# A change to a kernel

A Trainium2 kernel in raw Bass for eight cores. Each change is traced through the code before it is run; then its result is given, and at the end why.

## The inputs

From the reference program:

~~~python
kernel_name = 'mk_seq_preln_d1_jaxref_1024_ed2715'
def setup_inputs(seed: int = 0):
    np.random.seed(seed)
    _w = jnp.asarray
    def _L0_attn_setup():
        import jax, jax.numpy as jnp
        import numpy as np
        B, S, E, H = (2, 2048, 1024, 16)
        D = E // H
        key = jax.random.key(seed)
        ks = jax.random.split(key, 8)
        hidden_states = jax.random.normal(ks[0], (B, S, E), dtype=jnp.float32)
        Wq = jax.random.normal(ks[1], (E, E), dtype=jnp.float32) * 0.02
        Wk = jax.random.normal(ks[2], (E, E), dtype=jnp.float32) * 0.02
        Wv = jax.random.normal(ks[3], (E, E), dtype=jnp.float32) * 0.02
        bq = jnp.zeros((E,), jnp.float32)
        bk = jnp.zeros((E,), jnp.float32)
        bv = jnp.zeros((E,), jnp.float32)
        eye = jnp.eye(E, dtype=jnp.float32)
        Wfq = eye + jax.random.normal(ks[4], (E, E), dtype=jnp.float32) * 0.02
        Wfk = eye + jax.random.normal(ks[5], (E, E), dtype=jnp.float32) * 0.02
        bfq = jnp.zeros((E,), jnp.float32)
        bfk = jnp.zeros((E,), jnp.float32)
        return dict(hidden_states=hidden_states, Wq=Wq, bq=bq, Wk=Wk, bk=bk, Wv=Wv, bv=bv, Wfq=Wfq, bfq=bfq, Wfk=Wfk, bfk=bfk)
    _L0_attn_in = _L0_attn_setup()
    def _L0_ffn_setup():
        import jax, jax.numpy as jnp
        import numpy as np
        HIDDEN = 1024
        INNER = 4096
        def _weight_quant(w):
            scale = 1.0 / jnp.clip(jnp.mean(jnp.abs(w)), 1e-05)
            wq = jnp.clip(jnp.round(w * scale), -1.0, 1.0) / scale
            return w + jax.lax.stop_gradient(wq - w)
        def _act_quant(x):
            scale = 127.0 / jnp.clip(jnp.max(jnp.abs(x), axis=-1, keepdims=True), 1e-05)
            xq = jnp.clip(jnp.round(x * scale), -128.0, 127.0) / scale
            return x + jax.lax.stop_gradient(xq - x)
        def _bitlinear(x, w):
            return jnp.einsum('bsi,oi->bso', _act_quant(x), _weight_quant(w))
        key = jax.random.key(seed)
        k0, k1, k2, k3 = jax.random.split(key, 4)
        x = jax.random.normal(k0, (4, 2048, HIDDEN), dtype=jnp.float32)
        w_gate = jax.random.normal(k1, (INNER, HIDDEN), dtype=jnp.float32) / np.sqrt(HIDDEN)
        w_up = jax.random.normal(k2, (INNER, HIDDEN), dtype=jnp.float32) / np.sqrt(HIDDEN)
        w_down = jax.random.normal(k3, (HIDDEN, INNER), dtype=jnp.float32) / np.sqrt(INNER)
        return {'x': x, 'w_gate': w_gate, 'w_up': w_up, 'w_down': w_down}
    _L0_ffn_in = _L0_ffn_setup()
    _d = {
        "L0_attn_hidden_states": _L0_attn_in["hidden_states"],
        "L0_attn_Wq": _L0_attn_in["Wq"],
        "L0_attn_bq": _L0_attn_in["bq"],
        "L0_attn_Wk": _L0_attn_in["Wk"],
        "L0_attn_bk": _L0_attn_in["bk"],
        "L0_attn_Wv": _L0_attn_in["Wv"],
        "L0_attn_bv": _L0_attn_in["bv"],
        "L0_attn_Wfq": _L0_attn_in["Wfq"],
        "L0_attn_bfq": _L0_attn_in["bfq"],
        "L0_attn_Wfk": _L0_attn_in["Wfk"],
        "L0_attn_bfk": _L0_attn_in["bfk"],
        "L0_ffn_w_gate": _L0_ffn_in["w_gate"],
        "L0_ffn_w_up": _L0_ffn_in["w_up"],
        "L0_ffn_w_down": _L0_ffn_in["w_down"],
    }
    _x0 = _d["L0_attn_hidden_states"]
    _d["L0_attn_hidden_states"] = jax.random.normal(jax.random.fold_in(jax.random.key(seed), 1), (4, 4096, 1024), dtype=_x0.dtype)
    del _x0
    return _d
~~~

## The kernel

This version passes the check below. Parts that the changes do not touch are left out, as marked.

~~~python
import numpy as np
import ml_dtypes
import concourse.bass as bass
import concourse.mybir as mybir
from concourse.bass_utils import run_bass_kernel_spmd
from contextlib import ExitStack
F32 = mybir.dt.float32
F16 = mybir.dt.float16
BF16 = mybir.dt.bfloat16
I32 = mybir.dt.int32
F8 = mybir.dt.float8e4
AX = mybir.AxisListType.X
ALU = mybir.AluOpType
ACTF = mybir.ActivationFunctionType
bfd = ml_dtypes.bfloat16
D = 1024
CH = D // 128
DI = 4096
NPAIR = 8
PSTR = 130
EPS = 1e-5
TQ = 16
TKV = 32
NQ = TQ * 128
ROUND32 = 12582912.0
ROUND16 = 1536.0
DEFER = 5
NE = 8
NWST = 4
NWF = 3
NP1 = 10
NRET = 3
NPRE = 3
LAG = 3
NXF = 6
PAIR0 = 2
NPT = 3
FIRST_D = (4, 4)
class Token:
    def __init__(self, name):
        self.name = name
        self.sem = None
        self.val = None
class Program:
    COUNT = {"tensor": "cPE", "vector": "cDV", "scalar": "cAC",
             "gpsimd": "cGP"}
    def __init__(self):
        self.lists = {"tensor": [], "vector": [], "scalar": [], "sync": [],
                      "gpsimd": []}
        self.tokens = {}
        self.count = {}
    def at(self, *name):
        if name not in self.tokens:
            self.tokens[name] = Token(name)
        return self.tokens[name]
    def put(self, eng, fn, after=(), done=None, sem=None):
        by = 16 if sem else 1
        sem = sem or (self.COUNT[eng] if done else None)
        if sem:
            self.count[sem] = self.count.get(sem, 0) + by
        if done:
            tok = self.at(*done)
            assert tok.val is None, done
            tok.sem, tok.val = sem, self.count[sem]
        self.lists[eng].append((fn, tuple(a for a in after if a), sem, by))
    def run(self, eng, e, sems):
        seen = {}
        for fn, after, sem, by in self.lists[eng]:
# ... lines 69 to 82 left out
def build_nc():
    nc = bass.Bass("TRN2", target_bir_lowering=False,
                   dynamic_dma_scratch_size=1024)
    P = Program()
    at = P.at
    def ext(name, shape, dt=F32):
        return nc.dram_tensor(name, shape, dt, kind="ExternalInput")
# ... lines 90 to 96 left out
    y_out = nc.dram_tensor("y", [NQ, D], F32, kind="ExternalOutput")
    s_eq = nc.dram_tensor("s_eq", [TQ * D, 128], BF16, kind="Internal")
    s_hq = nc.dram_tensor("s_hq", [2 * DI, 128], BF16, kind="Internal")
    top = [1152]
    def region(size):
        top[0] += size
        assert top[0] <= 229344, top[0]
        return top[0] - size
    def sb(name, n, dt, off):
        return nc.alloc_sbuf_tensor_at(name, [128, n], dt, offset=off)
# ... lines 107 to 114 left out
    identb = sb("identb", 128, BF16, rSM)
# ... lines 116 to 151 left out
    hqs = sb("hqs", DI, BF16, rLG)
# ... lines 153 to 157 left out
    NEQ = len(eqs)
# ... lines 159 to 180 left out
    def hqT_at(t, c):
        if t % 3 < 2:
            b = (hqTa, hqTb)[t % 3]
        else:
            b, c = (hqTc, hqTd)[c // 16], c % 16
        return b, c * 128
    def hqT_half(t, k):
        b, o = hqT_at(t, 16 * k)
        return b[:, o:o + 2048]
    def wd_q(r, c):
        return wd8[:, r * 16 * D:(r + 1) * 16 * D].rearrange(
            "p (j i) -> p j i", i=D)[:, :, 512 * c:512 * c + 512]
    def wsum(k):
        return wsm[:, k * 8192:(k + 1) * 8192].rearrange(
            "p (j i) -> p j i", i=512)
    MORD = (3, 5, 4, 2, 1, 7, 6)
    M_L = {1: (0, 0), 2: (1, 0), 3: (0, 0), 4: (1, 1), 5: (0, 1), 6: (1, 0),
           7: (0, 1)}
    M_R = {1: wsum(0), 2: wd_q(0, 0), 3: wsum(1), 4: wsum(2), 5: wd_q(1, 1),
           6: wd_q(0, 1), 7: wd_q(1, 0)}
    M_W = {1: ("ws", 0, 7), 2: None, 3: ("ws", 1, 7), 4: ("ws", 2, 7),
           5: None, 6: ("ws", 3, 7), 7: ("ws", 4, 7)}
    M_E = {1: 3, 2: 2, 3: None, 4: None, 5: 1, 6: 5, 7: 4}
    M_C = {1: [(0, 0, 1), (1, 1, 1)], 2: [(1, 0, 1), (1, 1, -1)],
           3: [(0, 1, 1), (1, 1, 1)], 4: [(0, 0, 1), (1, 0, 1)],
           5: [(0, 0, -1), (0, 1, 1)], 6: [(1, 1, 1)], 7: [(0, 0, 1)]}
    M_LAST = {}
# ... lines 208 to 210 left out
    def y_done(t, h):
        if t < 2 * PAIR0:
            return at("y", t, h)
        return at("yp", t // 2, M_LAST[t % 2, h], t % 2, h)
    def hqT_free(t):
        if t < 2 * PAIR0:
            return at("down", t, 1)
        return at("M", t // 2, MORD[-1])
    def down_at(t):
        if t == TQ:
            return [("P", TQ // 2 - 1, MORD)]
        if t < 2 * PAIR0 + 2:
            return [("D", k) for k in
                    {4: (1,), 5: (2, 3)}.get(t, ())]
        p = t // 2 - 1
        n = 4 if t < TQ - 2 else 2
        return [("P", p, MORD[n:] if t % 2 else MORD[:n])]
    def xf(t, a=0, b=D):
        s = t % NXF
        r = xr if s < 4 else xr2
        s = s % 4
        return r[:, s * D + a:s * D + b]
    def xT_of(i):
        return xTs[i if i < NE else (i - NE) % 5]
    def vraw(i):
        return vra[:, i * D:(i + 1) * D] if i < 4 else vrb[i - 4][...]
    sems = {}
    st = ExitStack()
    ps = st.enter_context(nc.psum_tensor("ps", [128, 4096], F32))
    AB = [ps[:, 0:1024], ps[:, 1024:2048]]
    G = [ps[:, 0:512], ps[:, 512:1024]]
    U = [ps[:, 1024:1536], ps[:, 1536:2048]]
    T = ps[:, 2048:2560]
    Tb, Th = T.bitcast(BF16), T.bitcast(F16)
    KB = [ps[:, 2560:3072], ps[:, 3072:3584], ps[:, 3584:4096]]
    def pe(fn, after=(), done=None):
        P.put("tensor", fn, after, done)
    def dv(fn, after=(), done=None):
        P.put("vector", fn, after, done)
    def ac(fn, after=(), done=None):
        P.put("scalar", fn, after, done)
    def gp(fn, after=(), done=None):
        P.put("gpsimd", fn, after, done)
    def sp(sem, out, in_, after=(), done=None):
        P.put("sync", lambda e: e.dma_start(out, in_), after, done, sem)
    def spt(sem, out, in_, after=(), done=None):
        P.put("sync", lambda e: e.dma_start(out, in_, transpose=True), after,
              done, sem)
    def acd(sem, out, in_, after=(), done=None):
        P.put("scalar", lambda e: e.dma_start(out, in_), after, done, sem)
    chunks = []
    wnat3 = wnat[...].rearrange("p (j d) -> p j d", d=D)
    def rows(name, j, dst):
        return (name, j, w_in[name].ap()[j * 128:(j + 1) * 128, :],
                lambda s: s, dst[:, j * D:(j + 1) * D])
    def block(b, h):
        return ("wk", 2 * b + h,
                w_in["wk"].ap()[h * 512:(h + 1) * 512,
                                b * 256:(b + 1) * 256]
                .rearrange("(j p) c -> p j c", p=128),
                lambda s: s.rearrange("p (j c) -> p j c", c=256),
                wnat3[:, 4 * h:4 * h + 4, b * 256:(b + 1) * 256])
    chunks += [rows("wvT", j, wv) for j in range(CH)]
    chunks += [rows("wfkT", j, wfT) for j in range(CH)]
    chunks += [block(b, h) for b in range(4) for h in range(2)]
    for j in range(CH):
        chunks += [rows("wq", j, wnat), rows("wfqT", j, wfT)]
    NV = 24
    chunk_id = {(c[0], c[1]): n for n, c in enumerate(chunks)}
    def cast_of(name, j):
        return at("cast", chunk_id[name, j])
    def slot_of(n):
        return stage[:, (n % 8) * D:(n % 8 + 1) * D]
    def load_chunk(n):
        name, j, src, view, _ = chunks[n]
        sp(f"dS{n % 8}", view(slot_of(n)), src,
           [at("cast", n - 8) if n >= 8 else None], ("chunk", n))
    def on_dve(n):
        return n >= 8 and (n % 2 == 0 if n < NV else n % 4 != 3)
    def cast_chunk(n, engs="va"):
        name, j, _, view, o_ = chunks[n]
        if ("v" if on_dve(n) else "a") not in engs:
            return
        i_ = view(slot_of(n))
        after = [at("chunk", n)]
        if n >= NV:
            after.append(at("BK"))
        if on_dve(n):
            dv(lambda e: e.tensor_copy(o_, i_), after, ("cast", n))
        else:
            ac(lambda e: e.activation(o_, i_, ACTF.Copy, bias=0.0, scale=1.0),
               after, ("cast", n))
    WI = [wg_in, wu_in, wd_in]
    def unit_src(w, u):
        if w < 2:
            c, h = u // 2, u % 2
            return WI[w].ap()[c * 128:(c + 1) * 128, h * 2048:(h + 1) * 2048]
        return wd_in.ap()[u * 256:(u + 1) * 256, :].rearrange(
            "(c p) i -> p c i", p=128)
    def unit_dst(w, u):
        return (wg8, wu8, wd8)[w][:, u * 2048:(u + 1) * 2048]
    kept = list(range(16 - NRET, 16))
    rest = list(range(16 - NRET))
    units = [(1, 1, u) for u in rest + kept] + [(1, 0, u) for u in rest]
    units += [(2, 1, u) for u in kept] + [(1, 0, u) for u in kept]
    own = [(2, 1, u) for u in rest] + [(2, 0, u) for u in kept + rest]
    for u in range(NP1):
        own[4 * u + 3:4 * u + 3] = [(1, 2, u)]
    units += own
    NA = len(units)
    units += [(1, 2, u) for u in range(NP1, 16)]
    units += [(2, 2, u) for u in kept + rest]
    unit_id = {k: n for n, k in enumerate(units)}
    cq_slot = {5 + m: m for m in range(9)}
    slot_len = [4 + (4 if i >= NE else 0) +
                (4 if i in cq_slot or TQ <= i < TKV - DEFER else 0)
                for i in range(TKV - 2)]
    slot_units = {i: [] for i in range(TKV)}
    for n in range(NPRE, NA):
        want = sum(slot_len[:4]) + (n + 1 - NPRE) * sum(slot_len[4:]) / (
            NA - NPRE)
        slot_units[next(i for i in range(TKV - 2) if sum(
            slot_len[:i + 1]) >= want - 1e-6)].append(n)
    unit_slot = {n: i for i, l in slot_units.items() for n in l}
    wslot_of, k = [], 0
    for n, (ps_, w, u) in enumerate(units):
        if w < 2 and u in kept:
            wslot_of.append(None)
# ... lines 339 to 343 left out
    before = {}
    for n, s in enumerate(wslot_of):
# ... lines 346 to 348 left out
        before[n] = at("unit", earlier[-1]) if earlier else None
    last_x = max(m for m in range(len(units)) if wslot_of[m] == NWST - 1)
    def wslot(n):
        s = wslot_of[n]
        if s is None:
            k = units[n][2] - 16 + NRET
            return keep[units[n][1]][:, k * 2048:(k + 1) * 2048]
        return wst[:, s * 2048:(s + 1) * 2048]
    ready = {0: [at("CQ", 8)], 1: [at("cast", len(chunks) - 1),
                                   at("cast", len(chunks) - 2)]}
    def unit_load(n, put=None):
        ps_, w, u = units[n]
        dst = wslot(n)
        if w == 2:
            dst = dst.rearrange("p (c i) -> p c i", i=D)
        if w == 2 and ps_ == 2 and u in kept:
            return
        if wslot_of[n] is None:
            if ps_ == 1:
                (put or sp)(f"dR{w}{u}", dst, unit_src(w, u), ready[w], ("wld", n))
            return
        (put or sp)(f"dW{wslot_of[n]}", dst, unit_src(w, u), [before[n]],
                    ("wld", n))
    def unit_gp(n):
        ps_, w, u = units[n]
        if ps_ == 2:
            b = wslot(n)
            gp(lambda e: e.tensor_scalar(
                b, b, msum[:, 4 + w:5 + w], ROUND32, op0=ALU.mult,
                op1=ALU.add),
                [at("unit", unit_id[1, w, u]) if u in kept else
                 at("wld", n), at("scale", w)], ("usc", n))
# ... lines 381 to 404 left out
    def mean_dv1(w):
        dv(lambda e: e.reduce_sum(msum[:, w:w + 1],
                                  absc[:, 16 * w:16 * w + 16], axis=AX),
           [at("unit", unit_id[1, w, 15])], ("msum", w))
    def mean_pe(w, tfree):
        pe(lambda e: e.matmul(T[:, 0:1], ones[...], msum[:, w:w + 1],
                              start=True, stop=True),
           [at("msum", w), tfree], ("MN", w))
    def mean_dv2(w):
        dv(lambda e: e.tensor_scalar(
            msum[:, 12 + w:13 + w], T[:, 0:1], 1.0 / (D * DI), EPS,
            op0=ALU.mult, op1=ALU.max), [at("MN", w)], ("mean", w))
        dv(lambda e: e.reciprocal(msum[:, 4 + w:5 + w],
                                  msum[:, 12 + w:13 + w]),
           [at("mean", w)], ("scale", w))
        f = 1.0 / 127.0 if w < 2 else 1.0
        dv(lambda e: e.tensor_scalar(
            msum[:, 8 + w:9 + w], msum[:, 12 + w:13 + w], f, None,
            op0=ALU.mult), [at("mean", w)], ("deq", w))
# ... lines 424 to 431 left out
    def xsrc(i):
        t, src = (i, x_oth) if i < TQ else (i - TQ, x_own)
        return src.ap()[t * 128:(t + 1) * 128, :]
# ... lines 435 to 438 left out
    item_bank = {}
    def item(key, lhs, rhs, after, done, freed, bank=None):
        b = item_no[0] % 2 if bank is None else bank
        item_no[0] += 1
# ... lines 443 to 453 left out
    def w_rhs(w):
        return lambda c, h: w[:, c * D + 512 * h:c * D + 512 * h + 512]
    def x_lhs(i):
        x = xT_of(i)
        return lambda c: x[:, c * 128:c * 128 + 128]
    def bank4(i):
        return ps[:, 1024 * i:1024 * i + 512].bitcast(BF16)
    def pe_xt4(i):
        for c in range(CH):
            pe(lambda e, c=c: e.transpose(
                bank4(i)[:, c * 128:(c + 1) * 128],
                xh[:, c * 128:(c + 1) * 128], identb[...]),
               [at("XH", i), at("ids")] if c == 0 else (),
               ("XT", i) if c == CH - 1 else None)
    def pe_v4(i, j):
        for h in range(2):
            pe(lambda e, h=h: e.matmul(
                ps[:, 1024 * i + 512 * h:1024 * i + 512 * h + 512],
                xT_of(i)[:, j * 128:j * 128 + 128],
                wv[:, j * D + 512 * h:j * D + 512 * h + 512],
                start=(j == 0), stop=(j == CH - 1)),
               [at("XTe", i), cast_of("wvT", j)] if h == 0 else (),
               ("V", i) if h == 1 and j == CH - 1 else None)
# ... lines 477 to 486 left out
    def brep_lhs(k):
        return lambda c: brep[:, k * D + c * 128:k * D + c * 128 + 128]
    t_free = [at("VR", 2)]
    def pe_xt(i):
        for c in range(CH):
            pe(lambda e, c=c: e.transpose(
                Tb[:, c * 128:(c + 1) * 128], xh[:, c * 128:(c + 1) * 128],
                identb[...]),
               [at("XH", i), at("ids"), t_free[0]] if c == 0 else (),
               ("XT", i) if c == CH - 1 else None)
        t_free[0] = at("XTe", i)
    def pe_kv(i):
        s = i % 2
        for pr in range(NPAIR):
            o = KB[pr // 3][:, PSTR * (pr % 3):PSTR * (pr % 3) + 129]
            pe(lambda e, pr=pr, o=o: e.matmul(
                o, ek[:, s * D + pr * 128:s * D + pr * 128 + 128],
                vst[:, s * 1040 + pr * PSTR:s * 1040 + pr * PSTR + 129],
                start=(i == 0 and pr % 3 == 0),
                stop=(i == TKV - 1 and pr in (2, 5, 7))),
               [at("VC", i), at("VR", 2), at("VR", 3)] if pr == 0 else (),
               ("KV", i) if pr == NPAIR - 1 else None)
    def pe_k(i):
        item(("K", i), x_lhs(i), w_rhs(wck),
             [at("XTe", i), at("CKe", 7), at("CKe", 6)], ("K", i),
             at("TK", i))
    def pe_v(i):
        item(("V", i), x_lhs(i), w_rhs(wv),
             [at("XTe", i)], ("V", i), at("VR" if i < NE else "VC", i))
    def pe_q(t, bank=None):
        item(("Q", t), x_lhs(TQ + t), w_rhs(wcq), [at("CQe", 7)], ("Q", t),
             at("TQ", t), bank)
    def pe_cq(m):
        if m < 8:
            item(("CQ", m), lambda c: wnat[:, c * D + m * 128:
                                           c * D + m * 128 + 128],
                 w_rhs(wfT), [cast_of("wq", 7), cast_of("wfqT", 7)],
                 ("CQ", m), at("CQe", m))
        else:
            item(("CQ", 8), brep_lhs(1), w_rhs(wfT), [at("brep", 1)],
                 ("CQ", 8), at("CQe", 8))
# ... lines 528 to 542 left out
    for i in range(TKV):
# ... lines 544 to 551 left out
        if i in mean_at:
            mean_pe(mean_at[i], t_free[0])
            t_free[0] = at("mean", mean_at[i])
        if i == TKV - 1:
            pe_q(late_q[0])
# ... lines 557 to 564 left out
    pe_q(late_q[1])
    def pe_ctx(t, part, bank, free):
        prs = range(3 * part, min(3 * part + 3, NPAIR))
        for k, pr in enumerate(prs):
            pe(lambda e, k=k, pr=pr: e.matmul(
                bank[:, PSTR * k:PSTR * k + PSTR],
                eld[t % 2][:, pr * 128:pr * 128 + 128],
                kvs[:, pr * PSTR:pr * PSTR + PSTR],
                start=(k == 0), stop=(pr in (2, 5, 7))),
               [at("eld", t), at("kvs", 0), at("kvs", 2), free]
               if k == 0 else (),
               ("ctx", t, part) if pr in (2, 5, 7) else None)
    def pe_at(t):
        for c in range(CH):
            pe(lambda e, c=c: e.transpose(
                Th[:, c * 128:(c + 1) * 128], aq16[:, c * 128:(c + 1) * 128],
                identh[...]),
               [at("aq16", t), t_free[0]] if c == 0 else (),
               ("AT", t) if c == CH - 1 else None)
        t_free[0] = at("aqT", t)
    def pe_down(t, h):
        for c in range(32):
            b, o = hqT_at(t, c)
            pe(lambda e, c=c, b=b, o=o: e.matmul(
                KB[1 + h], b[:, o:o + 128],
                wd8[:, c * D + 512 * h:c * D + 512 * h + 512],
                start=(c == 0), stop=(c == 31)),
               [at("hqT", t, c // 16), at("unit", unit_id[2, 2, c // 2]),
                at("y", t - 1, h) if t else at("cm", LAG + 1, 1 + h)],
               ("down", t, h) if c == 31 else None)
    m_free = [at("y", 2 * PAIR0 - 1, 0), at("y", 2 * PAIR0 - 1, 1)]
    m_bank, m_no = {}, [0]
    def pe_m(p, m):
        k = m_no[0] % 2
        m_no[0] += 1
        m_bank[p, m] = KB[1 + k]
        a, r = M_L[m]
        l_ = hqT_half(2 * p + a, r)
        ts = (2 * p, 2 * p + 1) if m in (4, 2, 1, 7, 6) else (2 * p,)
        after = [m_free[k]] + [at("hqT", t, h) for t in ts for h in range(2)]
        after.append(at(*M_W[m]) if p == PAIR0 and M_W[m] else None)
        after.append(at("e", p, M_E[m], 1) if M_E[m] else None)
        for c in range(16):
            pe(lambda e, c=c: e.matmul(
                KB[1 + k], l_[:, c * 128:c * 128 + 128], M_R[m][:, c, :],
                start=(c == 0), stop=(c == 15)),
               after if c == 0 else (), ("M", p, m) if c == 15 else None)
        a, h, _ = M_C[m][-1]
        m_free[k] = at("yp", p, m, a, h)
    def pe_downs(t):
        for d in down_at(t):
            if d[0] == "D":
                pe_down(d[1], 0)
                pe_down(d[1], 1)
            else:
                for m in d[2]:
                    pe_m(d[1], m)
    for p in range(3):
        pe_ctx(0, p, KB[p], None)
    pe_q(late_q[2])
    pe_q(late_q[3], 0)
    pe_q(late_q[4], 1)
    pe_at(0)
    gfree = {0: [at("TQ", late_q[3])], 1: [at("TQ", late_q[3])]}
    ufree = {0: [at("TQ", late_q[4])], 1: [at("TQ", late_q[4])]}
    def hqe(t, g):
        return ("hqT", t, g // 2) if g % 2 else ("hqe", t, g)
    def pe_hqt(t, g):
        for c in range(CH):
            o = g * D + c * 128
            pe(lambda e, c=c, o=o: e.transpose(
                Tb[:, c * 128:(c + 1) * 128], hqs[:, o:o + 128], identb[...]),
               [at("hq", t, g), t_free[0]] if c == 0 else (),
               ("HT", t, g) if c == CH - 1 else None)
        t_free[0] = at(*hqe(t, g))
    def pe_half(t, oc, out, w8, after, done):
        a = aqT[:, (t % 2) * D:(t % 2 + 1) * D]
        for c in range(CH):
            pe(lambda e, c=c: e.matmul(
                out, a[:, c * 128:c * 128 + 128],
                w8[:, c * DI + 512 * oc:c * DI + 512 * oc + 512],
                start=(c == 0), stop=(c == CH - 1)),
               after if c == 0 else (), done if c == CH - 1 else None)
    WL = max(unit_id[2, w, u] for w in range(2) for u in range(16))
    def ctx_bank(t, part):
        return KB[part] if t <= LAG + 1 else (KB[0], T, KB[0])[part]
    for t in range(TQ):
        if 0 < t <= LAG:
            for k in range(3):
                pe_ctx(t + 1, k, KB[k], at("cm", t, 2) if k == 0 else None)
        for oc in range(8):
            b = oc % 2
            pe_half(t, oc, G[b], wg8,
                    gfree[b] + [at("aqT", t), at("unit", WL)], ("G", t, oc))
            pe_half(t, oc, U[b], wu8, ufree[b], ("U", t, oc))
            gfree[b], ufree[b] = [at("silu", t, oc)], [at("h", t, oc)]
            if t == 1 and oc == 1:
                mean_pe(2, t_free[0])
                t_free[0] = at("mean", 2)
            if oc == 0 and (t == 0 or LAG < t < TQ - 1):
                pe_ctx(t + 1, 0, KB[0], at("cm", t, 2))
                if t == 0:
                    pe_ctx(t + 1, 1, KB[1], None)
                    pe_ctx(t + 1, 2, KB[2], None)
                else:
                    pe_ctx(t + 1, 1, T, t_free[0])
                    t_free[0] = at("cm", t + 1, 1)
            if LAG < t < TQ - 1 and oc == 1:
                pe_ctx(t + 1, 2, KB[0], at("cm", t + 1, 0))
            if 0 < t <= NPT and 2 <= oc < 6:
                pe_hqt(t - 1, oc - 2)
            if t + 1 < TQ and oc == 6:
                pe_at(t + 1)
            if (t, oc) == FIRST_D:
                pe_down(0, 0)
                pe_down(0, 1)
        pe_downs(t)
    pe_downs(TQ)
    def load_x(i):
        s = i % 4
        sp(f"dX{s}", xr[:, s * D:(s + 1) * D], xsrc(i),
           [at("XH", i - 4) if i >= 4 else None], ("x", i))
    def load_bias(n, dst, done, after=()):
        sp("dC" + n, dst[...], b_in[n].ap().rearrange("(a d) -> a d", a=1)
           .broadcast_to([128, D]), after, done)
    sp("dC0", identb[...], id_b.ap())
    sp("dC0", identh[...], id_h.ap(), (), ("ids",))
    load_x(0)
    load_x(1)
    load_chunk(0)
    load_chunk(1)
    load_x(2)
    load_chunk(2)
    load_chunk(3)
    load_x(3)
    for n in range(4, 8):
        load_chunk(n)
    for i in range(4, NE):
        load_x(i)
    sp("dC2", b8[:, 0:CH], bk8.ap())
    sp("dC2", b8[:, CH:2 * CH], bq8.ap(), (), ("b8",))
    for n in range(8, NV):
        load_chunk(n)
    load_bias("bfk", bkc, ("bfk",))
    for n in range(4):
        unit_load(n)
    for n in range(NV, NV + 8):
        load_chunk(n)
    unit_load(4)
    def load_xf(t):
        if t < 4:
            free = at("XH", TKV - 4 + t)
        elif t < NXF:
            free = at("unit", last_x)
        else:
            free = at("yst", t - NXF)
        s = t % NXF
        sp(f"dX{s}" if s < 4 else f"dF{s}", xf(t), xsrc(TQ + t), [free],
           ("x2in", t))
    for i in range(TKV):
        if i < 2:
            for n in range(NV + 8 + 4 * i, NV + 12 + 4 * i):
                load_chunk(n)
        if i == NE:
            load_bias("bfq", bqc, ("bfq",), [at("VE", 7)])
            load_bias("bv", bvb, ("biases",), [at("VE", 5)])
        if 4 <= i < TKV - 4:
            load_x(i + 4)
        elif i >= TKV - 4:
            load_xf(i + 4 - TKV)
        for n in slot_units[i]:
            if n > 4 and wslot_of[n] is not None:
                unit_load(n)
    def load_eld(t):
        free = (at("ctx", t - 2, 2) if t >= 2 else
                (at("KV", TKV - 1) if t == 1 else None))
        spt(f"dL{t % 2}", eld[t % 2][...], s_eq.ap()[t * D:(t + 1) * D, :],
            [at("eqs", t), free], ("eld", t))
    def store_y(t):
        sp(f"dY{t % NXF}", y_out.ap()[t * 128:(t + 1) * 128, :], xf(t),
           [y_done(t, 0), y_done(t, 1)], ("yst", t))
    def hq_out(t):
        for h in range(2):
            move_hq(t, h)
    def hq_back(t):
        for h in range(2):
            load_hq(t, h)
    def move_hq(t, h):
        r = s_hq.ap()[(t % 2) * DI + 2048 * h:(t % 2) * DI + 2048 * h + 2048, :]
        sp(f"dH{h}", r.rearrange("(c n) k -> n c k", n=128),
           hqs[:, 2048 * h:2048 * h + 2048].rearrange(
               "p (c k) -> p c k", k=128),
           [at("hq", t, 2 * h), at("hq", t, 2 * h + 1),
            at("hqT", t - 2, h) if t >= 2 else None], ("hst", t, h))
    def load_hq(t, h):
        r = s_hq.ap()[(t % 2) * DI + 2048 * h:(t % 2) * DI + 2048 * h + 2048, :]
        b, o = hqT_at(t, 16 * h)
        spt(f"dG{h}", b[:, o:o + 2048], r,
            [at("hst", t, h), hqT_free(t - 3) if t >= 3 else None,
             at("Q", TQ - 1), at("EQ", TQ - 2)] +
            [at("eqs", TQ - 1 - k) for k in range(NEQ)], ("hqT", t, h))
# ... lines 766 to 771 left out
    for t in range(TQ):
        if t + 2 < TQ:
            load_eld(t + 2)
        if t > NPT:
            hq_out(t - 1)
            hq_back(t - 1)
        if t > LAG:
            store_y(t - 1 - LAG)
        if NXF <= t + 2 < TQ:
            load_xf(t + 2)
# ... lines 782 to 785 left out
    P.put("sync", lambda e: e.nop(),
          [at("yst", t) for t in range(TQ - NXF, TQ)])
    def dv_stats(i):
        s = i % 4
        x = xr[:, s * D:(s + 1) * D]
        for h in range(2):
            dv(lambda e, h=h: e.bn_stats(
                bnst[:, s * 12 + 6 * h:s * 12 + 6 * h + 6],
                x[:, 512 * h:512 * h + 512]), [at("x", i)], ("bn", i, h))
        dv(lambda e: e.bn_aggr(mv[:, 2 * s:2 * s + 2],
                               bnst[:, s * 12:s * 12 + 12]),
           [at("bn", i, 0), at("bn", i, 1)], ("mv", i))
    def ac_r(i):
        s = i % 4
        ac(lambda e: e.activation(
            lnv[:, s:s + 1], mv[:, 2 * s + 1:2 * s + 2], ACTF.Ln,
            bias=cst[:, 0:1], scale=1.0), [at("mv", i), at("memset")],
           ("lnv", i))
        ac(lambda e: e.activation(
            rr[:, s:s + 1], lnv[:, s:s + 1], ACTF.Exp, bias=0.0,
            scale=-0.5), [at("lnv", i)], ("r", i))
    def dv_xh(i):
        s = i % 4
        dv(lambda e: e.tensor_scalar(
            xh[...], xr[:, s * D:(s + 1) * D], mv[:, 2 * s:2 * s + 1],
            rr[:, s:s + 1], op0=ALU.subtract, op1=ALU.mult),
           [at("r", i), at("XT", i - 1) if i else None], ("XH", i))
    def dv_xte(i):
        b = bank4(i) if i < 4 else Tb
        dv(lambda e: e.tensor_copy(xT_of(i)[...], b),
           [at("XT", i)], ("XTe", i))
    def dv_logits(key, o, bias, after, done):
        b = AB[item_bank[key]]
        dv(lambda e: e.tensor_tensor(o, b, bias[...], op=ALU.add),
           after, done)
    def dv_max(o, col, after, done):
        dv(lambda e: e.reduce_max(nm[:, col:col + 1], o, axis=AX,
                                  negate=True), after, done)
    def dv_tk(i):
        o = lg[:, 0:D]
        dv_logits(("K", i), o, bkc,
                  [at("K", i), at("BKe"), at("EK", i - 1) if i else None],
                  ("TK", i))
        dv_max(o, i % 2, [at("TK", i)], ("MK", i))
# ... lines 830 to 836 left out
    def dv_tq(t):
        o, free = lq_at[t]
        dv_logits(("Q", t), o, bqc, [at("Q", t), at("CQe", 8)] + free,
                  ("TQ", t))
    def dv_mq(t):
        dv_max(lq_at[t][0], 2 + t % 6,
               [at("TQ", t), at("EQ", t - 6) if t >= 6 else None],
               ("MQ", t))
    def dv_rz(i):
        s = i % 2
        dv(lambda e: e.reciprocal(rz[:, s:s + 1], zk[:, s:s + 1]),
           [at("EK", i)], ("rz", i))
    def dv_cqe(m):
        b = AB[item_bank[("CQ", m)]]
        if m < 8:
            dv(lambda e: e.tensor_copy(wcq[:, m * D:(m + 1) * D], b),
               [at("CQ", m), at("VE", m // 2)], ("CQe", m))
        else:
            dv(lambda e: e.tensor_tensor(bqc[...], bqc[...], b, op=ALU.add),
               [at("CQ", m), at("bfq")], ("CQe", m))
    def dv_brep(k):
        dv(lambda e: e.tensor_copy(
            brep[:, k * D:(k + 1) * D].rearrange("p (c m) -> p c m", m=128),
            b8[:, k * CH:(k + 1) * CH].rearrange("p (c m) -> p c m", m=1)
            .broadcast_to([128, CH, 128])), [at("b8")], ("brep", k))
    def evac(put, o, i_, after, done):
        if put == "v":
            dv(lambda e: e.tensor_copy(o, i_), after, done)
        else:
            ac(lambda e: e.activation(o, i_, ACTF.Copy, bias=0.0, scale=1.0),
               after, done)
    def v_raw(i):
        b = (ps[:, 1024 * i:1024 * i + 1024] if i < 4 else
             AB[item_bank[("V", i)]])
        evac("v" if i == 2 else "a", vraw(i), b, [at("V", i)], ("VR", i))
    def cke(m):
        evac("v" if m % 2 == 0 else "a", wck[:, m * D:(m + 1) * D],
             AB[item_bank[("CK", m)]], [at("CK", m)], ("CKe", m))
    def dv_in(i):
        dv_stats(i)
        ac_r(i)
        dv_xh(i)
    dv(lambda e: e.memset(ones[...], 1.0), (), ("ones",))
    dv(lambda e: e.memset(cst[:, 0:1], EPS))
    dv(lambda e: e.memset(cst[:, 1:2], -ROUND32))
    dv(lambda e: e.memset(kvs[...], 0.0), (), ("memset",))
    for i in range(2):
        dv_stats(i)
        ac_r(i)
    cast_chunk(0)
    cast_chunk(1)
    dv_xh(0)
    dv_xte(0)
    dv_xh(1)
    dv_stats(2)
    ac_r(2)
    cast_chunk(2)
    cast_chunk(3)
    dv_xte(1)
    dv_xh(2)
    dv_xte(2)
    dv_stats(3)
    ac_r(3)
    for n in range(4, 8):
        cast_chunk(n)
    dv_xh(3)
    dv_xte(3)
    for i in (4, 5):
        dv_stats(i)
        ac_r(i)
    dv_xh(4)
    for i in range(3):
        v_raw(i)
    dv_xte(4)
    v_raw(3)
    dv_xh(5)
    for i in range(5, NE):
        if i + 1 < NE:
            dv_stats(i + 1)
            ac_r(i + 1)
        dv_xte(i)
        if i + 1 < NE:
            dv_xh(i + 1)
        cast_chunk(2 * i - 2)
        cast_chunk(2 * i - 1)
# ... lines 922 to 953 left out
    for i in range(TKV):
        dv_rz(i)
        if NE <= i + 2 < TKV:
            dv_xh(i + 2)
        if i < 4:
            for n in range(NV + 4 * i, NV + 4 * i + 4):
                if n not in (NV, NV + 1, NV + 2, NV + 4):
                    cast_chunk(n, "v")
        if NE <= i + 3 < TKV:
            dv_stats(i + 3)
        if i in mean_at:
            mean_dv1(mean_at[i])
# ... lines 966 to 975 left out
    dv_tq(late_q[0])
    def kvs_evac(put, name):
        banks = (0,) if name == 0 else (1, 2)
        for b in banks:
# ... lines 980 to 993 left out
    dv_tq(late_q[1])
    def dv_ctx(t, part, bank):
        npr = 3 if part < 2 else 2
        r = rden[:, 6 * part:6 * part + 2 * npr]
# ... lines 998 to 1031 left out
    def dv_ln2a(t):
        x2 = xf(t)
        xall = [at("x2", t, p) for p in range(3)]
        for h in range(2):
            dv(lambda e, h=h: e.bn_stats(
                bn2[:, 6 * h:6 * h + 6], x2[:, 512 * h:512 * h + 512]),
               xall, ("bn2", t, h))
        dv(lambda e: e.bn_aggr(mv2[...], bn2[...]),
           [at("bn2", t, 0), at("bn2", t, 1)], ("mv2", t))
        dv(lambda e: e.tensor_scalar(
            tmp[...], x2, mv2[:, 0:1], None, op0=ALU.subtract),
           [at("mv2", t), at("aq16", t - 1) if t else None], ("xc", t))
    def dv_ln2b(t):
        if t:
            s = 8 * (t % 2)
            rsqrt(l2[:, s:s + 1], t)
# ... lines 1048 to 1066 left out
    def ac_aq(t):
        s = 8 * (t % 2)
        ac(lambda e: e.activation(
            aq16[...], tmp[...], ACTF.Copy, bias=ROUND16,
            scale=l2[:, s + 4:s + 5]),
           [at("f2", t), at("AT", t - 1) if t else None], ("aq16", t))
    def dv_aqt(t):
        s = t % 2
        dv(lambda e: e.tensor_scalar(
            aqT[:, s * D:(s + 1) * D], Th, -ROUND16, None, op0=ALU.add),
           [at("AT", t)], ("aqT", t))
# ... lines 1078 to 1089 left out
    def dv_dsc(t):
        d = 8 * (t % 4)
        dv(lambda e: e.tensor_scalar(
            hsc[:, d + 3:d + 4], hsc[:, d + 1:d + 2], msum[:, 10:11],
            None, op0=ALU.mult), [at("hc", t), at("deq", 2)],
           ("dsc", t))
        dv(lambda e: e.tensor_scalar(
            hsc[:, d + 4:d + 5], hsc[:, d + 1:d + 2], msum[:, 10:11],
            -1.0, op0=ALU.mult, op1=ALU.mult), [at("hc", t), at("deq", 2)],
           ("ndsc", t))
    def dv_yp(p, m):
        for a, h, sg in M_C[m]:
            t = 2 * p + a
            x2 = xf(t, 512 * h, 512 * h + 512)
            k = 8 * (t % 4) + (3 if sg > 0 else 4)
            dv(lambda e, x2=x2, k=k: e.scalar_tensor_tensor(
                x2, m_bank[p, m], hsc[:, k:k + 1], x2, op0=ALU.mult,
                op1=ALU.add),
               [at("M", p, m), at("dsc", t), at("ndsc", t), y_prev.get((t, h))],
               ("yp", p, m, a, h))
            y_prev[t, h] = at("yp", p, m, a, h)
    y_prev = {}
    def dv_e(p, k):
        a, b = 2 * p, 2 * p + 1
        o, i, op, after = {
            1: ((a, 1), (a, 0), ALU.add, []),
            2: ((b, 0), (b, 1), ALU.add, []),
            3: ((a, 0), (b, 1), ALU.add, [at("M", p, 3)]),
            4: ((a, 1), (a, 0), ALU.subtract, [at("M", p, 5)]),
            5: ((b, 0), (a, 0), ALU.subtract, [at("M", p, 2)])}[k]
        after = after + [at("hqT", t, h) for t in {o[0], i[0]}
                         for h in range(2)]
        after += {3: [at("e", p, 1, 1)], 4: [at("e", p, 3, 1)],
                  5: [at("e", p, 3, 1), at("e", p, 2, 1)]}.get(k, [])
        for n in range(2):
            o_ = hqT_half(*o)[:, D * n:D * n + D]
            i_ = hqT_half(*i)[:, D * n:D * n + D]
            dv(lambda e, o_=o_, i_=i_: e.tensor_tensor(o_, o_, i_, op=op),
               after, ("e", p, k, n))
    def w_sum(put, k, j):
        o, x, y, op = [
            (wsum(0), wd_q(0, 0), wd_q(1, 1), ALU.add),
            (wsum(1), wd_q(0, 1), wd_q(1, 1), ALU.subtract),
            (wsum(2), wd_q(1, 0), wd_q(0, 0), ALU.subtract),
            (wd_q(0, 1), wd_q(0, 1), wd_q(0, 0), ALU.add),
            (wd_q(1, 0), wd_q(1, 0), wd_q(1, 1), ALU.add)][k]
        sl = slice(2 * j, 2 * j + 2)
        after = [at("unit", len(units) - 1)]
        if k > 2:
            after += [at("down", 2 * PAIR0 - 1, 1),
                      at("ws", (1, 2)[k - 3], 7)]
        put(lambda e: e.tensor_tensor(o[:, sl, :], x[:, sl, :], y[:, sl, :],
                                      op=op, saturate=False), after,
            ("ws", k, j))
# ... lines 1144 to 1160 left out
                    dv_e(p, 3)
                if m == 5:
                    dv_e(p, 4)
                if m == 2:
                    dv_e(p, 5)
    def dv_y(t, h):
        x2 = xf(t, 512 * h, 512 * h + 512)
        if h == 0:
            dv_dsc(t)
        dv(lambda e: e.scalar_tensor_tensor(
            x2, KB[1 + h], hsc[:, 8 * (t % 4) + 3:8 * (t % 4) + 4], x2,
            op0=ALU.mult, op1=ALU.add),
           [at("down", t, h), at("dsc", t)], ("y", t, h))
    def dv_hqe(t, g):
        b, o = hqT_at(t, 8 * g)
        dv(lambda e: e.tensor_copy(b[:, o:o + D], Tb),
           [at("HT", t, g), at("Q", TQ - 1), at("EQ", TQ - 2)] +
           [at("eqs", TQ - 1 - k) for k in range(NEQ)], hqe(t, g))
    def dv_h(t, oc):
        s, s2, k = 8 * (t % 2), 4 * (t % 2), oc // 2
        sl = silu[:, (oc % 2) * 512:(oc % 2) * 512 + 512]
        dv(lambda e: e.scalar_tensor_tensor(
            hmid[:, 512 * oc:512 * oc + 512], U[oc % 2], l2[:, s + 6:s + 7],
            sl, op0=ALU.mult, op1=ALU.mult),
           [at("U", t, oc), at("silu", t, oc), at("sgu", t, 1),
            at("hq", t - 1, k) if t else
            (at("EQ", late_q[2 * k - 2]) if k > 1 else None)],
           ("h", t, oc))
        if oc % 2:
            dv(lambda e: e.tensor_reduce(
                hmx[:, s2 + k:s2 + k + 1], hmid[:, D * k:D * k + D],
                axis=AX, op=ALU.max, apply_absolute_value=True),
               [at("h", t, oc), at("h", t, oc - 1)], ("hmx", t, k))
    def dv_hscale(t):
        s, s2 = 8 * (t % 4), 4 * (t % 2)
        dv(lambda e: e.tensor_reduce(hsc[:, s:s + 1], hmx[:, s2:s2 + 4],
                                     axis=AX, op=ALU.max),
           [at("hmx", t, 3)], ("hm", t))
        dv(lambda e: e.tensor_scalar(
            hsc[:, s + 1:s + 2], hsc[:, s:s + 1], EPS, 1.0 / 127.0,
            op0=ALU.max, op1=ALU.mult), [at("hm", t)], ("hc", t))
        dv(lambda e: e.reciprocal(hsc[:, s + 2:s + 3], hsc[:, s + 1:s + 2]),
           [at("hc", t)], ("hs", t))
    ws_dve = {(7, j): [(3, j)] for j in range(8)}
    ws_down = {1: [(1, j) for j in range(8)], 2: [(2, j) for j in range(4)],
               3: [(2, j) for j in range(4, 8)]}
    for t in range(TQ):
        if t == 1:
            mean_dv1(2)
        if 0 < t <= LAG:
            for k in range(3):
                dv_ctx(t + 1, k, ctx_bank(t + 1, k))
        for oc in range(8):
            dv_h(t, oc)
            if 0 < t <= NPT and 2 <= oc < 6:
                dv_hqe(t - 1, oc - 2)
            if t == 1 and oc == 1:
                mean_dv2(2)
            if t + 1 < TQ:
                if oc == 0 and not 0 < t <= LAG:
                    dv_ctx(t + 1, 0, ctx_bank(t + 1, 0))
                    dv_ctx(t + 1, 1, ctx_bank(t + 1, 1))
                if oc == 1 and not 0 < t <= LAG:
                    dv_ctx(t + 1, 2, ctx_bank(t + 1, 2))
                if oc == 2:
# ... lines 1226 to 1234 left out
            if (t, oc) == FIRST_D:
                dv_y(0, 0)
                dv_y(0, 1)
            for k, j in ws_dve.get((t, oc), ()):
                w_sum(dv, k, j)
        dv_hscale(t)
# ... lines 1241 to 1244 left out
    def ac_ek(i):
        ac(lambda e: e.activation(
            ek[:, (i % 2) * D:(i % 2 + 1) * D], lg[:, 0:D], ACTF.Exp,
            bias=nm[:, i % 2:i % 2 + 1], scale=1.0,
            accum_out=zk[:, i % 2:i % 2 + 1]),
           [at("MK", i), at("KV", i - 2) if i >= 2 else None], ("EK", i))
    def ac_ve(i):
        s = i % 2
        b = vraw(i) if i < NE else AB[item_bank[("V", i)]]
        ac(lambda e: e.activation(
            vst[:, s * 1040:(s + 1) * 1040]
            .rearrange("p (c k) -> p c k", k=PSTR)[:, :, 0:128],
            b.rearrange("p (c k) -> p c k", k=128), ACTF.Copy, bias=0.0,
            scale=rz[:, s:s + 1]),
           [at("VR" if i < NE else "V", i), at("rz", i),
            at("KV", i - 2) if i >= 2 else None],
           ("VE", i))
        ac(lambda e: e.activation(
            vst[:, s * 1040:(s + 1) * 1040]
            .rearrange("p (c k) -> p c k", k=PSTR)[:, :, 128:129],
            rz[:, s:s + 1].rearrange("p (c k) -> p c k", c=1)
            .broadcast_to([128, NPAIR, 1]), ACTF.Copy, bias=0.0, scale=1.0),
           (), ("VC", i))
    def ac_eq(t):
        k = t % NEQ
        ac(lambda e: e.activation(
            eqs[k][...], lq_at[t][0], ACTF.Exp,
            bias=nm[:, 2 + t % 6:3 + t % 6], scale=1.0),
           [at("MQ", t), at("eqs", t - NEQ) if t >= NEQ else at("CQ", 8)],
           ("EQ", t))
        acd(f"dE{k}", s_eq.ap()[t * D:(t + 1) * D, :].rearrange(
            "(c n) k -> n c k", n=128),
            eqs[k][...].rearrange("p (c k) -> p c k", k=128),
            [at("EQ", t)], ("eqs", t))
    ac_ek(0)
    ac_ek(1)
    for i in range(TKV):
        us = slot_units[i]
        ac_ve(i)
        for w in (1, 0):
            if i == (14, 4)[w]:
                for u in kept:
                    unit_load(unit_id[1, w, u], acd)
        if i < 4:
            for n in range(NV + 4 * i, NV + 4 * i + 4):
                if n not in (NV, NV + 1, NV + 2, NV + 4):
                    cast_chunk(n, "a")
        for n in us[0:1]:
            unit_ac(n)
        if NE <= i + 3 < TKV:
            ac_r(i + 3)
        if i in slot_q:
            ac_eq(slot_q[i])
        for n in us[1:]:
            unit_ac(n)
        if 0 < i < TKV - 1:
# ... lines 1301 to 1313 left out
    def ac_silu(t, oc):
        s = 8 * (t % 2)
        ac(lambda e: e.activation(
            silu[:, (oc % 2) * 512:(oc % 2) * 512 + 512], G[oc % 2],
            ACTF.Silu, bias=0.0, scale=l2[:, s + 5:s + 6]),
           [at("G", t, oc), at("sgu", t, 0),
            at("h", t, oc - 2) if oc >= 2 else
            at("h", t - 1, oc + 6) if t else
            (at("eqs", late_q[0]) if oc else at("Q", late_q[2]))],
           ("silu", t, oc))
    def ac_hq(t, g):
        ac(lambda e: e.activation(
            hqs[:, g * D:(g + 1) * D], hmid[:, g * D:(g + 1) * D],
            ACTF.Copy, bias=-ROUND32, scale=1.0),
           [at("hr", t, g)] + ([at("HT", t - 1, g) if t <= NPT else
                                at("hst", t - 1, g // 2)] if t else
                               [at("EQ", TQ - 4), at("EQ", TQ - 2)]),
           ("hq", t, g))
    for t in range(TQ):
        us = ffn_units.get(t, {})
        early = 0 < t <= LAG + 1
        for oc in range(8):
            if early and oc < 2:
# ... lines 1337 to 1343 left out
            if oc in us:
                unit_ac(us[oc])
                if us[oc] + NWF < len(units):
                    unit_load(us[oc] + NWF, acd)
        if t > LAG:
            for g in range(4):
                ac_hq(t, g)
    def gp_xb(t):
        gp(lambda e: e.tensor_tensor(xf(t), xf(t), bvb[...], op=ALU.add),
           [at("x2in", t), at("biases")], ("xb", t))
    def gp_hr(t, g):
        o = hmid[:, g * D:(g + 1) * D]
        k = 8 * (t % 4) + 2
        gp(lambda e: e.tensor_scalar(
            o, o, hsc[:, k:k + 1], ROUND32, op0=ALU.mult, op1=ALU.add),
           [at("hs", t)], ("hr", t, g))
    for i in range(TKV):
        for n in slot_units[i]:
            unit_gp(n)
    gp_xb(0)
    gp_xb(1)
    ws_pool = {5: [(0, j) for j in range(8)], 6: [(4, j) for j in range(8)]}
    for t in range(TQ):
        if t:
            for g in range(4):
                gp_hr(t - 1, g)
        if t + 2 < TQ and t != FIRST_D[0]:
            gp_xb(t + 2)
        for n in ffn_units.get(t, {}).values():
            unit_gp(n)
        if t == FIRST_D[0]:
            gp_xb(t + 2)
        for k, j in ws_pool.get(t, ()):
            w_sum(gp, k, j)
    for g in range(4):
        gp_hr(TQ - 1, g)
    names = sorted(P.count)
    for n in names:
        sems[n] = st.enter_context(nc.semaphore(n))
    with nc.Block() as blk:
        blk.tensor(lambda e: P.run("tensor", e, sems))
        blk.vector(lambda e: P.run("vector", e, sems))
        blk.scalar(lambda e: P.run("scalar", e, sems))
        blk.gpsimd(lambda e: P.run("gpsimd", e, sems))
        blk.sync(lambda e: P.run("sync", e, sems))
    st.close()
    return nc
def _layouts(inputs):
    def f32(n):
        return np.asarray(inputs[n], np.float32)
    hs = f32("L0_attn_hidden_states")
    B, S, _ = hs.shape
# ... lines 1396 to 1421 left out
def kernel(**inputs):
    nc = build_nc()
    res = run_bass_kernel_spmd(nc, _layouts(inputs), core_ids=list(range(8)))
    B, S, E = inputs["L0_attn_hidden_states"].shape
    out = np.empty((B, S, E), np.float32)
    half = S // 2
    for c in range(2 * B):
        b, h = c // 2, c % 2
        out[b, h * half:(h + 1) * half] = res.results[c]["y"]
    return out
~~~

## The check

Each version is built for the chip and then run in the instruction-level simulator with its race detector on. The run must end, and the outputs must be finite and agree with the reference within bounds. A version can fail by a data race, a semaphore race, a deadlock, NaN or inf, wrong values, a read of memory that it has not written, or a refusal by the build. The simulator fills memory that was never written with NaN and refuses most reads of bytes that still belong to an earlier tile.

## Change 1, to the kernel above

~~~diff
--- before.py
+++ after.py
@@ -281,9 +281,9 @@
         return at("cast", chunk_id[name, j])
     def slot_of(n):
         return stage[:, (n % 8) * D:(n % 8 + 1) * D]
-    def load_chunk(n):
+    def load_chunk(n, put=None):
         name, j, src, view, _ = chunks[n]
-        sp(f"dS{n % 8}", view(slot_of(n)), src,
+        (put or sp)(f"dS{n % 8}", view(slot_of(n)), src,
            [at("cast", n - 8) if n >= 8 else None], ("chunk", n))
     def on_dve(n):
         return n >= 8 and (n % 2 == 0 if n < NV else n % 4 != 3)
@@ -590,7 +590,7 @@
                 wd8[:, c * D + 512 * h:c * D + 512 * h + 512],
                 start=(c == 0), stop=(c == 31)),
                [at("hqT", t, c // 16), at("unit", unit_id[2, 2, c // 2]),
-                at("y", t - 1, h) if t else at("cm", LAG + 1, 1 + h)],
+                at("y", t - 1, h) if t else at(*hqe(NPT - 1, 2 + h))],
                ("down", t, h) if c == 31 else None)
     m_free = [at("y", 2 * PAIR0 - 1, 0), at("y", 2 * PAIR0 - 1, 1)]
     m_bank, m_no = {}, [0]
@@ -630,13 +630,15 @@
     def hqe(t, g):
         return ("hqT", t, g // 2) if g % 2 else ("hqe", t, g)
     def pe_hqt(t, g):
+        bank = KB[1 + g % 2].bitcast(BF16)
         for c in range(CH):
             o = g * D + c * 128
             pe(lambda e, c=c, o=o: e.transpose(
-                Tb[:, c * 128:(c + 1) * 128], hqs[:, o:o + 128], identb[...]),
-               [at("hq", t, g), t_free[0]] if c == 0 else (),
+                bank[:, c * 128:(c + 1) * 128], hqs[:, o:o + 128],
+                identb[...]),
+               [at("hq", t, g), at(*hqe(t, g - 2)) if g > 1 else
+                at("cm", t + 2, 1 + g)] if c == 0 else (),
                ("HT", t, g) if c == CH - 1 else None)
-        t_free[0] = at(*hqe(t, g))
     def pe_half(t, oc, out, w8, after, done):
         a = aqT[:, (t % 2) * D:(t % 2 + 1) * D]
         for c in range(CH):
@@ -651,7 +653,8 @@
     for t in range(TQ):
         if 0 < t <= LAG:
             for k in range(3):
-                pe_ctx(t + 1, k, KB[k], at("cm", t, 2) if k == 0 else None)
+                pe_ctx(t + 1, k, KB[k], at("cm", t, 2) if k == 0 else
+                       at(*hqe(t - 2, 1 + k)) if t > 1 else None)
         for oc in range(8):
             b = oc % 2
             pe_half(t, oc, G[b], wg8,
@@ -687,15 +690,11 @@
     def load_bias(n, dst, done, after=()):
         sp("dC" + n, dst[...], b_in[n].ap().rearrange("(a d) -> a d", a=1)
            .broadcast_to([128, D]), after, done)
+    load_x(0)
     sp("dC0", identb[...], id_b.ap())
     sp("dC0", identh[...], id_h.ap(), (), ("ids",))
-    load_x(0)
     load_x(1)
-    load_chunk(0)
-    load_chunk(1)
     load_x(2)
-    load_chunk(2)
-    load_chunk(3)
     load_x(3)
     for n in range(4, 8):
         load_chunk(n)
@@ -880,12 +879,15 @@
     dv(lambda e: e.memset(cst[:, 0:1], EPS))
     dv(lambda e: e.memset(cst[:, 1:2], -ROUND32))
     dv(lambda e: e.memset(kvs[...], 0.0), (), ("memset",))
-    for i in range(2):
-        dv_stats(i)
-        ac_r(i)
+    for n in range(4):
+        load_chunk(n, acd)
+    dv_stats(0)
+    ac_r(0)
+    dv_xh(0)
+    dv_stats(1)
+    ac_r(1)
     cast_chunk(0)
     cast_chunk(1)
-    dv_xh(0)
     dv_xte(0)
     dv_xh(1)
     dv_stats(2)
@@ -1173,7 +1175,8 @@
            [at("down", t, h), at("dsc", t)], ("y", t, h))
     def dv_hqe(t, g):
         b, o = hqT_at(t, 8 * g)
-        dv(lambda e: e.tensor_copy(b[:, o:o + D], Tb),
+        bank = KB[1 + g % 2].bitcast(BF16)
+        dv(lambda e: e.tensor_copy(b[:, o:o + D], bank),
            [at("HT", t, g), at("Q", TQ - 1), at("EQ", TQ - 2)] +
            [at("eqs", TQ - 1 - k) for k in range(NEQ)], hqe(t, g))
     def dv_h(t, oc):
@@ -1201,7 +1204,7 @@
             op0=ALU.max, op1=ALU.mult), [at("hm", t)], ("hc", t))
         dv(lambda e: e.reciprocal(hsc[:, s + 2:s + 3], hsc[:, s + 1:s + 2]),
            [at("hc", t)], ("hs", t))
-    ws_dve = {(7, j): [(3, j)] for j in range(8)}
+    ws_dve = {(6 + k, j): [(3 + k, j)] for k in range(2) for j in range(8)}
     ws_down = {1: [(1, j) for j in range(8)], 2: [(2, j) for j in range(4)],
                3: [(2, j) for j in range(4, 8)]}
     for t in range(TQ):
@@ -1282,7 +1285,7 @@
         us = slot_units[i]
         ac_ve(i)
         for w in (1, 0):
-            if i == (14, 4)[w]:
+            if i == (14, 7)[w]:
                 for u in kept:
                     unit_load(unit_id[1, w, u], acd)
         if i < 4:
@@ -1362,7 +1365,7 @@
             unit_gp(n)
     gp_xb(0)
     gp_xb(1)
-    ws_pool = {5: [(0, j) for j in range(8)], 6: [(4, j) for j in range(8)]}
+    ws_pool = {5: [(0, j) for j in range(8)]}
     for t in range(TQ):
         if t:
             for g in range(4):
@@ -1377,6 +1380,7 @@
             w_sum(gp, k, j)
     for g in range(4):
         gp_hr(TQ - 1, g)
+    print({n: (units[n], i) for i, l in slot_units.items() for n in l if units[n][2] > 12})
     names = sorted(P.count)
     for n in names:
         sems[n] = st.enter_context(nc.semaphore(n))
~~~

### Trace

1. The hunks in order.
 - `load_chunk` gains `put`; semaphores `dS0` to `dS7`, slots of `stage`.
 - `pe_down(0, h)` now waits on `hqe(NPT - 1, 2 + h)` instead of `cm(LAG+1, 1+h)`; banks KB[1], KB[2].
 - `pe_hqt` writes KB[1 + g % 2] viewed as BF16 instead of Tb, and drops the t_free link.
 - `pe_ctx` for tiles 1..3 gains waits on hqe for k = 1, 2.
 - Sync order: `load_x(0)` first, and chunks 0..3 leave the sync list.
 - Start of the vector section: `load_chunk(n, acd)` for n = 0..3; stats, r and XH reordered.
 - `dv_hqe` reads KB[1 + g % 2].
 - `ws_dve` takes k=3 at t=6 and k=4 at t=7; `ws_pool` loses k=4.
 - Kept loads for w=1 move from slot 4 to slot 7.
 - A print is added.

2. `load_chunk` and its new call site. Token values come from `put`: `self.count[sem] = self.count.get(sem, 0) + by`, then `tok.sem, tok.val = sem, self.count[sem]`. The value is therefore fixed by the order in which the Python calls are made, across all engines. Does the new call order match the order in which the DMAs can run on `dS0`?
 - Chunks: 8 + 8 + 8 + 16 = 40. Slot 0 serves n = 0, 8, 16, 24, 32.
 - The sync section is traced first. `for n in range(4, 8)` puts 4..7, `for n in range(8, NV)` puts 8..23, `range(NV, NV + 8)` puts 24..31, and the TKV loop puts 32..35 and 36..39.
 - On `dS0` chunk 8 gets value 16, chunk 16 gets 32, chunk 24 gets 48, chunk 32 gets 64.
 - Only afterwards, after the `memset` puts, does `for n in range(4): load_chunk(n, acd)` run. Chunk 0 gets 64 + 16 = 80. Chunks 1, 2 and 3 likewise get 80 on `dS1`, `dS2`, `dS3`.
 Before the change chunk 0 was put first and had 16.

3. Who waits for 80? `cast_chunk(0)` has `after = [at("chunk", n)]`, and `on_dve(0)` is false because n < 8, so it sits on ScalarE and waits for `dS0` at 80. Chunk 8 carries `[at("cast", n - 8) ...]`, that is cast 0. Chunk 16 needs cast 8, and so on. Before cast 0 only chunk 0's own DMA can add to `dS0`, so the semaphore stops at 16. Cast 0 needs 80, of which 64 lies behind cast 0. That is a closed cycle. The body of `run` is partly left out; the printed part takes its `after` from the lists, and the fixed `val` is what a token holds.

4. Could another engine release it, or could another failure come earlier?
 - ScalarE: four DMAs, lnv/r for 0, lnv/r for 1, then cast 0, which blocks. `ac_r(2)` is behind it.
 - VectorE: stats 0, XH 0, stats 1, XTe 0, XH 1, stats 2. Then `dv_xte(1)` waits for the transposes of item 1, and `dv_xh(2)` behind it waits for `r` 2, which is behind cast 0. Blocked.
 - PE: the transposes of item 0 can run; `pe_v4` for item 0, ahead of the transposes of item 1, waits for `cast_of("wvT", j)`, chunk 0 for j=0. Blocked at the latest there.
 - Sync: `load_x(4)` and `load_x(5)` wait for XH 0 and XH 1 and pass; `load_x(6)` waits for XH 2. Blocked.
 - Pool: its first work waits on scales and loads that are far behind.
 The mismatched value of chunk 8 (16, reachable by chunk 0's increment) would be a wrong meeting for cast 8. Cast 8 is on VectorE in the loop from i=5, behind `dv_xh(2)`, so that wait is never reached. No read of wrong stage data occurs before the stop.

5. Is the same pattern harmless elsewhere? `unit_load(..., acd)` for kept units uses `dR{w}{u}`, one DMA per name in pass 1, so order cannot matter. The FFN loads on `dW` are put after the sync section and also run after its loads. Those do not share the fault of `dS0` to `dS3`.

6. `pe_hqt` banks. A [128, 1024] BF16 result is 2048 bytes, one bank. For tile t = 1, g = 0 waits `cm(2, 1)` and g = 1 waits `cm(2, 2)`, the readers of KB[1] and KB[2] for that context. g = 2 waits `hqe(0, 0)` and g = 3 waits `hqe(0, 1)`, which is `("hqT", 0, 0)`; both name the copy from the same bank. At t = 2, `pe_ctx(3, 1, ...)` waits `hqe(0, 2)` and k = 2 waits `hqe(0, 3)`. At t = 3 the same holds for tile 1. The new waits close this.

7. `pe_down(0, h)` waits `hqe(2, 2)` for KB[1] and `hqe(2, 3)` for KB[2]. Those copies are the last readers of the two banks, as contexts from t = 5 on use KB[0] and T. The T chain in `pe_at` and the mean still goes through `t_free`. Closed.

8. Weight sums. k=3 at t=6 writes wd_q(0,1); it waits `down(3, 1)`, issued by PE at the end of t=5, and `ws(1, 7)`. k=4 at t=7 writes wd_q(1,0) and waits `ws(2, 7)`. M 7 and M 6 of pair 2 are in `MORD[4:]`, issued at the end of t=7, and wait on `("ws", 4, 7)` and `("ws", 3, 7)`. k=0 on Pool reads wd_q(0,0) and wd_q(1,1), neither written. The key set is covered without the Pool entry. `dv_downs`, where ws 1 and 2 are placed, is partly left out.

9. Kept loads at slot 7. Unit 13 is the first kept one. Its want is 16 + 11 · 272/71 = 58.1, and the slot sums reach 56 at slot 8 and 68 at slot 9, so its work is in slot 9, after the load in slot 7. No inversion. The print only reads existing tuples.

10. Weighing. The bank moves and weight sums close on printed waits. The certain fault is the put order of chunks 0..3: each gets 80 on its semaphore while 64 of that waits behind its own cast. It occurs on every schedule, near the kernel's start. The expected outcome is that ScalarE stops at cast 0 and every engine stalls behind it.

Verdict before the run: it deadlocks (chance of passing: 2 in 100).

### Result

The version deadlocked.

~~~text
DeadlockException: Deadlock detected!
simulate(): machine quiescent with 64 timeline(s) still parked — deadlock:
  core 0 I-133: parked on SemWait { wait: SyncWait { sync_type: semaphore, id: 100, ant_name: Some("cAC"), wait_mode: sem_ge_imm, wait_value: Some(5), wait_reg: None }, receive_overhead_ns: 29 }
~~~

## Trying a fix

Steps 2 to 4 of the trace found this fault. The parked wait `cAC` at 5 is for cast 0: `lnv` and `r` of items 0 and 1 take counts 1 to 4. Cast 0 itself waits for `dS0` at 80. The repair must put chunks 0 to 3 before chunks 8 to 11.

~~~diff
--- before.py
+++ after.py
@@ -691,4 +691,6 @@
         sp("dC" + n, dst[...], b_in[n].ap().rearrange("(a d) -> a d", a=1)
            .broadcast_to([128, D]), after, done)
+    for n in range(4):
+        load_chunk(n, acd)
     load_x(0)
     sp("dC0", identb[...], id_b.ap())
@@ -880,6 +882,4 @@
     dv(lambda e: e.memset(cst[:, 1:2], -ROUND32))
     dv(lambda e: e.memset(kvs[...], 0.0), (), ("memset",))
-    for n in range(4):
-        load_chunk(n, acd)
     dv_stats(0)
     ac_r(0)
~~~

Chunks 0 to 3 now take the value 16 and chunks 8 to 11 take 32, in the order in which the DMAs run. No printed call puts ScalarE work earlier, so the four loads still head its list. Chunk 8 still waits for cast 0, so the two issuing queues stay ordered on each slot. The bank moves, the weight sums and the later kept loads close on their printed waits; the remaining risk lies in the left-out lines. Chance of passing: 90 in 100.

The patched version passed the check.

The run confirms the count order: with the four calls first, each slot's waits can be met in turn. That cures the fault in the simulator, a chip run was not made, and gives up nothing of the change. "The repair must put chunks 0 to 3 before chunks 8 to 11" is too strong: separate semaphore names for the four loads would also break the cycle. No hunk was tested alone, and the check showed no second place that needs mending.

## Why change 1 failed

The rule comes from `Program.put`: a token's value is fixed when Python makes the call, whichever engine's list receives the entry. Before the change, `load_chunk` for every chunk was called in the sync section in rising order, so call order and run order agreed on each slot of `stage`. A chip would hang too, since no increment that cast 0 still needs can come before cast 0.

The trace in hindsight. The forecast of a deadlock was right. Steps 2 and 3 decided it, and their counts hold on recount.

Step 1 is false in one place: "`pe_ctx` for tiles 1..3 gains waits on hqe". The condition is `if t > 1`, so only loop trips 2 and 3, which issue contexts 3 and 4, gain them; step 6 has it right.

Step 4's PE sentence rests on left-out issue lines, and steps 2 and 3 lean on the partly left-out `run`. Step 8 leaves `dv_downs` open. The deadlock and the pass after the reorder settle the question of `dS0` to `dS3`. The patched version keeps the bank, weight-sum and slot changes, so no second fault showed there in that check.

To carry over. When a DMA is moved to another queue in a builder that numbers semaphore increments by call order, check that the calls on each semaphore are still made in the order in which the waits let their DMAs run, or give the moved DMA a semaphore of its own.
